# Start-up and layer switch: K weights loaded and split in two halves, with the start-up order rearranged

A Trainium2 kernel in raw Bass, reviewed for correctness before it was run.

## The reference

~~~python
import numpy as np
import jax
import jax.numpy as jnp
def _softmax(x, axis=-1):
    return jax.nn.softmax(x, axis=axis)
def _gelu(x):
    return jax.nn.gelu(x, approximate=True)
def _silu(x):
    return jax.nn.silu(x)
def _sigmoid(x):
    return jax.nn.sigmoid(x)
def _layernorm(x, axis=-1, eps=1e-05):
    m = jnp.mean(x, axis=axis, keepdims=True)
    v = jnp.var(x, axis=axis, keepdims=True)
    return (x - m) / jnp.sqrt(v + eps)
def _scatter_add(tgt, idx, src, axis=0):
    return tgt.at[idx].add(src)
def _segment_sum(src, seg, n):
    return jax.ops.segment_sum(src, seg, n)
kernel_name = 'mk_adj_resnorm_d2_adj_r2_d81ae5'
def setup_inputs(seed: int=0):
    np.random.seed(seed)
    _w = jnp.asarray
    def _rec_inputs():
        import jax
        import jax.numpy as jnp
        _gk = jax.random.key(seed)
        x = -0.000125 + 0.9999 * jax.random.normal(jax.random.fold_in(_gk, 1), (128, 64, 512), jnp.float32)
        _w = (1.0 + jnp.arange(64, dtype=jnp.float32)) ** (-0.5)
        _w = _w / _w.mean()
        _pij = jnp.clip(0.125 * _w[:, None] * _w[None, :], 0.0, 1.0)
        _a = jax.random.uniform(jax.random.fold_in(_gk, 2), (64, 64)) < _pij
        adj = _a.astype(jnp.int32)
        return (x, adj)
    x, adj = _rec_inputs()
    def _L0_gnn_setup():
        import jax, jax.numpy as jnp
        import numpy as np
        B, N, E, H = (64, 256, 512, 16)
        DH = E // H
        key = jax.random.key(seed)
        ks = jax.random.split(key, 5)
        x = jax.random.normal(ks[0], (B, N, E), dtype=jnp.float32)
        Wqkv = jax.random.normal(ks[1], (E, 3 * E), dtype=jnp.float32) * 0.02
        bqkv = jnp.zeros((3 * E,), dtype=jnp.float32)
        Wproj = jax.random.normal(ks[2], (E, E), dtype=jnp.float32) * 0.02
        bproj = jnp.zeros((E,), dtype=jnp.float32)
        adj = jax.random.randint(ks[3], (N, N), 0, 2, dtype=jnp.int32)
        return {'x': x, 'Wqkv': Wqkv, 'bqkv': bqkv, 'Wproj': Wproj, 'bproj': bproj, 'adj': adj}
    _L0_gnn_all = _L0_gnn_setup()
    _L0_gnn_in = {k: v for k, v in _L0_gnn_all.items() if k in ('Wqkv', 'bqkv', 'Wproj', 'bproj')}
    del _L0_gnn_all
    def _L1_gnn_setup():
        import jax, jax.numpy as jnp
        import numpy as np
        B, N, E, H = (64, 256, 512, 16)
        DH = E // H
        key = jax.random.key(seed)
        ks = jax.random.split(key, 5)
        x = jax.random.normal(ks[0], (B, N, E), dtype=jnp.float32)
        Wqkv = jax.random.normal(ks[1], (E, 3 * E), dtype=jnp.float32) * 0.02
        bqkv = jnp.zeros((3 * E,), dtype=jnp.float32)
        Wproj = jax.random.normal(ks[2], (E, E), dtype=jnp.float32) * 0.02
        bproj = jnp.zeros((E,), dtype=jnp.float32)
        adj = jax.random.randint(ks[3], (N, N), 0, 2, dtype=jnp.int32)
        return {'x': x, 'Wqkv': Wqkv, 'bqkv': bqkv, 'Wproj': Wproj, 'bproj': bproj, 'adj': adj}
    _L1_gnn_all = _L1_gnn_setup()
    _L1_gnn_in = {k: v for k, v in _L1_gnn_all.items() if k in ('Wqkv', 'bqkv', 'Wproj', 'bproj')}
    del _L1_gnn_all
    return {'x': x, 'adj': adj, 'L0_gnn_Wqkv': _L0_gnn_in['Wqkv'], 'L0_gnn_bqkv': _L0_gnn_in['bqkv'], 'L0_gnn_Wproj': _L0_gnn_in['Wproj'], 'L0_gnn_bproj': _L0_gnn_in['bproj'], 'L1_gnn_Wqkv': _L1_gnn_in['Wqkv'], 'L1_gnn_bqkv': _L1_gnn_in['bqkv'], 'L1_gnn_Wproj': _L1_gnn_in['Wproj'], 'L1_gnn_bproj': _L1_gnn_in['bproj']}
def reference(x, adj, L0_gnn_Wqkv, L0_gnn_bqkv, L0_gnn_Wproj, L0_gnn_bproj, L1_gnn_Wqkv, L1_gnn_bqkv, L1_gnn_Wproj, L1_gnn_bproj):
    import jax
    import jax.numpy as jnp
    def _L0_gnn_ref(x, Wqkv, bqkv, Wproj, bproj, adj):
        import jax, jax.numpy as jnp
        import numpy as np
        B, N, E, H = (64, 256, 512, 16)
        DH = E // H
        b, n, e = x.shape
        h, dh = (H, e // H)
        qkv = (x @ Wqkv + bqkv).reshape(b, n, 3, h, dh)
        qkv = jnp.transpose(qkv, (2, 0, 3, 1, 4))
        q, k, v = (qkv[0], qkv[1], qkv[2])
        mask = adj + jnp.eye(n, dtype=adj.dtype) > 0
        scale = 1.0 / jnp.sqrt(jnp.asarray(dh, dtype=x.dtype))
        scores = jnp.einsum('bhnd,bhmd->bhnm', q, k) * scale
        scores = jnp.where(mask[None, None], scores, jnp.finfo(scores.dtype).min)
        attn = jax.nn.softmax(scores, axis=-1)
        y = jnp.einsum('bhnm,bhmd->bhnd', attn, v)
        y = jnp.transpose(y, (0, 2, 1, 3)).reshape(b, n, e)
        return y @ Wproj + bproj
    def _L1_gnn_ref(x, Wqkv, bqkv, Wproj, bproj, adj):
        import jax, jax.numpy as jnp
        import numpy as np
        B, N, E, H = (64, 256, 512, 16)
        DH = E // H
        b, n, e = x.shape
        h, dh = (H, e // H)
        qkv = (x @ Wqkv + bqkv).reshape(b, n, 3, h, dh)
        qkv = jnp.transpose(qkv, (2, 0, 3, 1, 4))
        q, k, v = (qkv[0], qkv[1], qkv[2])
        mask = adj + jnp.eye(n, dtype=adj.dtype) > 0
        scale = 1.0 / jnp.sqrt(jnp.asarray(dh, dtype=x.dtype))
        scores = jnp.einsum('bhnd,bhmd->bhnm', q, k) * scale
        scores = jnp.where(mask[None, None], scores, jnp.finfo(scores.dtype).min)
        attn = jax.nn.softmax(scores, axis=-1)
        y = jnp.einsum('bhnm,bhmd->bhnd', attn, v)
        y = jnp.transpose(y, (0, 2, 1, 3)).reshape(b, n, e)
        return y @ Wproj + bproj
    x = _layernorm(x + _L0_gnn_ref(x, L0_gnn_Wqkv, L0_gnn_bqkv, L0_gnn_Wproj, L0_gnn_bproj, adj), axis=-1)
    x = _layernorm(x + _L1_gnn_ref(x, L1_gnn_Wqkv, L1_gnn_bqkv, L1_gnn_Wproj, L1_gnn_bproj, adj), axis=-1)
    return x
_drawn_inputs = setup_inputs
def setup_inputs(seed=0):
    import zlib
    import numpy as np
    out = dict(_drawn_inputs(seed))
    spreads = {'L0_gnn_bqkv': (0.0, 0.1),
     'L0_gnn_bproj': (0.0, 0.1),
     'L1_gnn_bqkv': (0.0, 0.1),
     'L1_gnn_bproj': (0.0, 0.1)}
    factors = {}
    for name, (base, spread) in spreads.items():
        noise = np.random.default_rng([zlib.crc32(name.encode()), seed]).standard_normal(out[name].shape)
        drawn = base * np.exp(spread * noise) if base else spread * noise
        out[name] = jnp.asarray(drawn.astype(out[name].dtype))
    for name, factor in factors.items():
        out[name] = (out[name] * factor).astype(out[name].dtype)
    return out
~~~

## The kernel before

This version passed the check below.

~~~python
import numpy as np
import concourse.bass as bass
from concourse import mybir
from contextlib import ExitStack
FP32 = mybir.dt.float32
FP32R = mybir.dt.float32r
INT32 = mybir.dt.int32
ALU = mybir.AluOpType
ACT = mybir.ActivationFunctionType
AX = mybir.AxisListType
GRAPHS, NODES, E, H = 128, 64, 512, 16
DH = E // H
P = 128
LAYERS = 2
Q = 32
PAIRS = GRAPHS * NODES // P
GROUP = 4
TOK = GROUP * P
KT = E // P
HG = P // DH
HALVES = NODES // Q
SLOTS = LAYERS * PAIRS
AHEAD = 2 * GROUP
LOAD = AHEAD + 2
X_RING = 4
UNROLL = 2 * GROUP
LOOPS = PAIRS // UNROLL - 1
TILES = 2 * KT
QKA = [[2], [4], [6], []]
QKM = [[], [], [7], []]
QKB = [[3], [5], [], [TILES, TILES + 1]]
SCALE = float(DH) ** -0.5
EPS = 1e-5
MASKED = 3.0e38
LOADED = 16
def gnn_kernel(nc, x, x_t, adj, ident, eye, weights, out):
    ctx = ExitStack()
    with ctx:
        def sb(name, shape, dt=FP32):
            return ctx.enter_context(nc.sbuf_tensor(name, shape, dt))
        def pb(name, shape):
            return ctx.enter_context(nc.psum_tensor(name, shape, FP32))
        def sem(name):
            return ctx.enter_context(nc.semaphore(name))
        hidden = nc.dram_tensor("hidden", [PAIRS * P, E], FP32, kind="Internal").ap()
        sources = [x, hidden]
        t_sources = [x_t, hidden]
        targets = [hidden, out]
        w_stage = sb("w_stage", [P, KT, 2 * E])
        wqk_h = sb("wqk_h", [P, KT, 2 * E], FP32R)
        wqk_l = sb("wqk_l", [P, KT, 2 * E], FP32R)
        wv_h = sb("wv_h", [P, KT, E], FP32R)
        wv_l = sb("wv_l", [P, KT, E], FP32R)
        wp_h = sb("wp_h", [P, KT, E], FP32R)
        wp_l = sb("wp_l", [P, KT, E], FP32R)
        b_qk = sb("b_qk", [P, LAYERS, TILES])
        b_v = sb("b_v", [P, LAYERS, E])
        b_p = sb("b_p", [P, LAYERS, E])
        idn = sb("idn", [P, P])
        adj_i = sb("adj_i", [P, NODES], INT32)
        eye_s = sb("eye_s", [P, NODES])
        mask = sb("mask", [P, NODES])
        minus_half = sb("minus_half", [P, 1])
        x_in = [sb(f"x_in{b}", [P, E]) for b in range(4)]
        xt_h = [sb(f"xt_h{b}", [P, KT, TOK], FP32R) for b in range(2)]
        xt_l = [sb(f"xt_l{b}", [P, KT, TOK], FP32R) for b in range(2)]
        q_t = [sb(f"q_t{b}", [P, KT, TOK]) for b in range(2)]
        k_t = [sb(f"k_t{b}", [P, KT, TOK]) for b in range(2)]
        k_x = sb("k_x", [P, KT, HG, P])
        v_s = [sb(f"v_s{b}", [P, E]) for b in range(2)]
        t_s = sb("t_s", [P, H * NODES])
        e_s = [sb(f"e_s{b}", [P, H * NODES]) for b in range(2)]
        p_t = sb("p_t", [P, H, 2, NODES])
        y_h = sb("y_h", [P, E], FP32R)
        y_l = sb("y_l", [P, E], FP32R)
        x_res = [sb(f"x_res{b}", [P, E]) for b in range(2)]
        z_out = [sb(f"z_out{b}", [P, E]) for b in range(2)]
        red = sb("red", [P, H * HALVES])
        red_x = sb("red_x", [P, H * HALVES])
        row_max = sb("row_max", [P, H])
        row_sum = sb("row_sum", [P, H * HALVES])
        row_inv = sb("row_inv", [P, H * HALVES])
        stats = sb("stats", [P, 6])
        mean_var = sb("mean_var", [P, 2])
        var_eps = sb("var_eps", [P, 1])
        minus_mean = sb("minus_mean", [P, 1])
        rstd = sb("rstd", [P, 1])
        ps_s = pb("ps_s", [P, H * NODES])
        ps_qk = [pb(f"ps_qk{b}", [P, TOK]) for b in range(2)]
        ps_v = pb("ps_v", [P, E])
        ps_t = pb("ps_t", [P, KT * P])
        ps_y = pb("ps_y", [P, E])
        ps_z = pb("ps_z", [P, E])
        ident_in = sem("ident_in")
        const_in = sem("const_in")
        bias_in = sem("bias_in")
        bias_qk_in = sem("bias_qk_in")
        wk_in = sem("wk_in")
        wq_in = sem("wq_in")
        w_rest_in = sem("w_rest_in")
        x_loaded = [sem(f"x_loaded{b}") for b in range(4)]
        res_loaded = [sem(f"res_loaded{b}") for b in range(2)]
        stored = [sem(f"stored{b}") for b in range(2)]
        zeroed = sem("zeroed")
        mask_step = sem("mask_step")
        w_high = sem("w_high")
        wk_low = sem("wk_low")
        wq_low = sem("wq_low")
        wv_low = sem("wv_low")
        wp_low = sem("wp_low")
        qk_done = sem("qk_done")
        v_done = sem("v_done")
        t_done = sem("t_done")
        s_done = sem("s_done")
        pv_done = sem("pv_done")
        proj_done = sem("proj_done")
        qk_kept = sem("qk_kept")
        xh_kept = sem("xh_kept")
        xt_kept = sem("xt_kept")
        kx_built = sem("kx_built")
        v_kept = sem("v_kept")
        masked = sem("masked")
        dve_step = sem("dve_step")
        shifted = sem("shifted")
        exp_done = sem("exp_done")
        inv_ready = sem("inv_ready")
        normed = sem("normed")
        pt_ready = sem("pt_ready")
        yh_kept = sem("yh_kept")
        yl_kept = sem("yl_kept")
        xb_ready = sem("xb_ready")
        z_ready = sem("z_ready")
        var_ready = sem("var_ready")
        pool_step = sem("pool_step")
        out_ready = sem("out_ready")
        V_CREDIT = YL_CREDIT = Z_CREDIT = 1
        SOFTMAX_STEPS = 4
        POOL_STEPS = 3
        W_HIGHS = 5
        Q_COLS, K_COLS = slice(0, E), slice(E, 2 * E)
        K_HALVES = [slice(E, E + E // 2), slice(E + E // 2, 2 * E)]
        class Slot:
            def __init__(self, layer, j, k):
                self.layer, self.j, self.k = layer, j, k
                self.p = k % GROUP
                self.last = not isinstance(j, int) or layer * PAIRS + UNROLL * j + k
                self.fixed = isinstance(j, int)
            def count(self, plus=0, each=1):
                return self.j * (UNROLL * each) + each * (self.layer * PAIRS + self.k + plus)
            def ring(self, plus, size, more=0):
                c = (self.layer * PAIRS + self.k + plus) // size + 1 + more
                return self.j * (UNROLL // size * LOADED) + LOADED * c
            def tiles(self, t):
                g = (self.layer * PAIRS + self.k) // GROUP + 1
                return self.j * (UNROLL // GROUP * TILES) + TILES * g + t + 1
            def tile_pair(self, t):
                return GROUP * (1 + t // TILES) - self.p
            def has(self, plus):
                return not self.fixed or self.count(plus) < SLOTS
            def pair(self, plus):
                m = self.layer * PAIRS + self.k + plus
                if self.fixed:
                    m += UNROLL * self.j
                    return m // PAIRS, (m % PAIRS) * P
                return self.layer, self.j * (UNROLL * P) + (self.k + plus) * P
        def run_slots(eng, slot, between=None, loops=LOOPS):
            for layer in range(LAYERS):
                with eng.Fori(0, loops) as j:
                    for k in range(UNROLL):
                        slot(Slot(layer, j, k))
                for j in range(loops, PAIRS // UNROLL):
                    for k in range(UNROLL):
                        slot(Slot(layer, j, k))
                if between is not None and layer + 1 < LAYERS:
                    between(layer + 1)
        def v_ahead(s, plus):
            return not s.has(GROUP + plus)
        def wait_qk_split(eng, layer):
            eng.wait_ge(wk_low, 2 * (layer + 1))
            eng.wait_ge(wq_low, layer + 1)
        block = ctx.enter_context(nc.Block())
        passed = sem("passed")
        CONSTS = 3 * LOADED
        @block.sync
        def _(sp):
            def load_x(layer, row, b):
                sp.dma_start(x_in[b][:], t_sources[layer][bass.ds(row, P), :]).then_inc(x_loaded[b], LOADED)
            def load_w_k(layer):
                w = weights[layer][0].rearrange("(t p) n -> p t n", p=P)
                sp.dma_start(w_stage[:, :, K_COLS], w[:, :, E:2 * E]).then_inc(wk_in, LOADED)
            def load_w_q(layer):
                w = weights[layer][0].rearrange("(t p) n -> p t n", p=P)
                sp.dma_start(w_stage[:, :, Q_COLS], w[:, :, 0:E]).then_inc(wq_in, LOADED)
            def load_w_rest(layer):
                w = weights[layer][0].rearrange("(t p) n -> p t n", p=P)
                wp = weights[layer][2].rearrange("(t p) n -> p t n", p=P)
                sp.dma_start(w_stage[:, :, 0:E], w[:, :, 2 * E:3 * E]).then_inc(w_rest_in, LOADED)
                sp.dma_start(w_stage[:, :, E:2 * E], wp).then_inc(w_rest_in, LOADED)
            sp.sem_inc(stored[0], LOADED)
            sp.sem_inc(stored[1], LOADED)
            for m in range(4):
                load_x(0, m * P, m)
            load_w_k(0)
            load_w_q(0)
            with nc.allow_non_contiguous_dma(reason="biases by partition, once"):
                for layer in range(LAYERS):
                    b = weights[layer][1][0:2 * E].rearrange("(t p) -> p t", p=P)
                    sp.dma_start(b_qk[:, layer, :], b).then_inc(bias_qk_in, LOADED)
            for m in range(4, 8):
                sp.wait_ge(xt_kept, m - 3)
                load_x(0, m * P, m % 4)
            sp.dma_start(eye_s[:], eye).then_inc(const_in, LOADED)
            for b in range(2):
                sp.dma_start(adj_i[b * NODES:(b + 1) * NODES, :], adj).then_inc(const_in, LOADED)
            for layer in range(LAYERS):
                b = weights[layer][1][2 * E:3 * E]
                sp.dma_start(b_v[:, layer, :], b.unsqueeze(0).to_broadcast([P, E])).then_inc(bias_in, LOADED)
                sp.dma_start(b_p[:, layer, :], weights[layer][3].unsqueeze(0).to_broadcast([P, E])).then_inc(bias_in, LOADED)
            sp.dma_start(x_res[0][:], sources[0][0:P, :]).then_inc(res_loaded[0], LOADED)
            sp.dma_start(idn[:], ident).then_inc(ident_in, LOADED)
            for m in range(8, LOAD):
                sp.wait_ge(xt_kept, m - 3)
                load_x(0, m * P, m % 4)
            wait_qk_split(sp, 0)
            load_w_rest(0)
            def slot(s):
                if s.fixed and s.j == LOOPS and s.layer + 1 < LAYERS and s.k == 0:
                    sp.wait_ge(wv_low, s.layer + 1)
                    sp.wait_ge(wp_low, s.layer + 1)
                    load_w_k(s.layer + 1)
                    load_w_q(s.layer + 1)
                if s.has(LOAD):
                    sp.wait_ge(xt_kept, s.count(LOAD - 3))
                    sp.sem_inc(passed, 1)
                    layer, row = s.pair(LOAD)
                    if layer > 0:
                        sp.wait_ge(stored[s.k % 2], s.ring(LOAD - PAIRS, 2, 1))
                        sp.sem_inc(passed, 1)
                    load_x(layer, row, (s.k + LOAD) % 4)
                if s.has(1):
                    sp.wait_ge(out_ready, s.count(0) + Z_CREDIT)
                    sp.sem_inc(passed, 1)
                    layer, row = s.pair(1)
                    if layer > 0:
                        sp.wait_ge(stored[(s.k + 1) % 2], s.ring(1 - PAIRS, 2, 1))
                        sp.sem_inc(passed, 1)
                    sp.dma_start(x_res[(s.k + 1) % 2][:], sources[layer][bass.ds(row, P), :]
                                 ).then_inc(res_loaded[(s.k + 1) % 2], LOADED)
                sp.wait_ge(out_ready, s.count(1) + Z_CREDIT)
                sp.sem_inc(passed, 1)
                layer, row = s.pair(0)
                sp.dma_start(targets[layer][bass.ds(row, P), :], z_out[s.k % 2][:]
                             ).then_inc(stored[s.k % 2], LOADED)
                if s.fixed and s.j == LOOPS and s.layer + 1 < LAYERS and s.k == GROUP:
                    wait_qk_split(sp, s.layer + 1)
                    load_w_rest(s.layer + 1)
            run_slots(sp, slot, loops=LOOPS - 1)
            for b in range(2):
                sp.wait_ge(stored[b], LOADED * (SLOTS // 2 + 1))
        @block.tensor
        def _(pe):
            def dense(ps, lhs_h, lhs_l, rhs_h, rhs_l):
                for t in range(KT):
                    nc.tensor.matmul(ps, lhs_l(t), rhs_h(t), start=(t == 0), stop=False)
                    nc.tensor.matmul(ps, lhs_h(t), rhs_l(t), start=False, stop=False)
                    last = nc.tensor.matmul(ps, lhs_h(t), rhs_h(t), start=False, stop=(t == KT - 1))
                return last
            def transpose_x(b):
                for t in range(KT):
                    last = nc.tensor.transpose(ps_t[:, t * P:(t + 1) * P], x_in[b][:, t * P:(t + 1) * P], idn[:])
                last.then_inc(t_done, 1)
            def qk_tile(t, par, count):
                par, t = (par + t // TILES) % 2, t % TILES
                c0 = E + t * P if t < KT else (t - KT) * P
                if isinstance(count, int) and count <= 2:
                    pass
                else:
                    pe.wait_ge(qk_kept, count - 2)
                dense(ps_qk[t % 2][:],
                      lambda r: wqk_h[:, r, c0:c0 + P], lambda r: wqk_l[:, r, c0:c0 + P],
                      lambda r: xt_h[par][:, r, :], lambda r: xt_l[par][:, r, :]).then_inc(qk_done, 1)
            def scores(par, p):
                for g in range(KT):
                    for b in range(2):
                        for nh in range(HALVES):
                            r, n0 = Q * (HALVES * b + nh), p * P + b * NODES + nh * Q
                            last = nc.tensor.matmul(
                                ps_s[r:r + Q, g * HG * NODES:(g + 1) * HG * NODES].rearrange("p (h m) -> p h m", h=HG),
                                q_t[par][:, g, n0:n0 + Q], k_x[:, g, :, b * NODES:(b + 1) * NODES],
                                start=True, stop=True)
                last.then_inc(s_done, 1)
            pe.wait_ge(xt_kept, GROUP)
            for t in range(TILES):
                if t == 0:
                    pe.wait_ge(wk_low, 1)
                if t == KT // 2:
                    pe.wait_ge(wk_low, 2)
                if t == KT:
                    pe.wait_ge(wq_low, 1)
                qk_tile(t, 0, t + 1)
            pe.wait_ge(qk_kept, TILES)
            pe.wait_ge(kx_built, 1)
            scores(0, 0)
            pe.wait_ge(xt_kept, AHEAD)
            qk_tile(TILES, 0, TILES + 1)
            pe.wait_ge(kx_built, 2)
            pe.wait_ge(masked, 1)
            scores(0, 1)
            qk_tile(TILES + 1, 0, TILES + 2)
            def next_tiles(s, tiles):
                for t in tiles:
                    if s.has(s.tile_pair(t)):
                        if t == TILES:
                            pe.wait_ge(xt_kept, s.count(AHEAD + 1))
                            if s.fixed and s.k < GROUP and s.layer + 1 < LAYERS:
                                pe.wait_ge(wk_low, 2 * s.layer + 3)
                        if t == KT // 2 and s.fixed and s.k == GROUP and s.layer + 1 < LAYERS:
                            pe.wait_ge(wk_low, 2 * s.layer + 4)
                        if t == KT and s.fixed and s.k > GROUP and s.layer + 1 < LAYERS:
                            pe.wait_ge(wq_low, s.layer + 2)
                        qk_tile(t, 1 - (s.k // GROUP) % 2, s.tiles(t))
            def next_scores(s):
                if s.has(2):
                    if s.p == GROUP - 2:
                        pe.wait_ge(qk_kept, s.tiles(TILES - 1))
                    pe.wait_ge(kx_built, s.count(3))
                    pe.wait_ge(masked, s.count(2))
                    scores(((s.k + 2) // GROUP) % 2, (s.k + 2) % GROUP)
            def values(s, plus):
                par, p = ((s.k + plus) // GROUP) % 2, (s.k + plus) % GROUP
                tok = slice(p * P, p * P + P)
                pe.wait_ge(v_kept, s.count(plus) + V_CREDIT)
                dense(ps_v[:],
                      lambda r: xt_h[par][:, r, tok], lambda r: xt_l[par][:, r, tok],
                      lambda r: wv_h[:, r, :], lambda r: wv_l[:, r, :]).then_inc(v_done, 1)
            def slot(s):
                next_tiles(s, QKA[s.p])
                if s.k == 0:
                    pe.wait_ge(wv_low, s.layer + 1)
                if not v_ahead(s, 0):
                    values(s, 0)
                next_tiles(s, QKM[s.p])
                if s.has(AHEAD) and s.pair(AHEAD)[0] > 0:
                    pe.wait_ge(ident_in, LOADED)
                    pe.wait_ge(x_loaded[s.k % 4], s.ring(AHEAD, 4))
                    pe.wait_ge(xt_kept, s.count(AHEAD))
                    transpose_x(s.k % 4)
                late = bool(QKM[s.p])
                if not late:
                    next_scores(s)
                pe.wait_ge(v_kept, s.count(1) + V_CREDIT)
                pe.wait_ge(pt_ready, s.count(1))
                pe.wait_ge(yl_kept, s.count(0) + YL_CREDIT)
                for g in range(KT):
                    for hh in range(HG):
                        h = HG * g + hh
                        last = nc.tensor.matmul(ps_y[DH * hh:DH * hh + DH, g * P:(g + 1) * P],
                                                v_s[s.k % 2][:, DH * h:DH * h + DH],
                                                p_t[:, h, :, :].rearrange("p b n -> p (b n)"),
                                                start=True, stop=True)
                last.then_inc(pv_done, 1)
                if late:
                    next_scores(s)
                next_tiles(s, QKB[s.p])
                if s.has(1) and v_ahead(s, 1):
                    values(s, 1)
                if s.k == 0:
                    pe.wait_ge(wp_low, s.layer + 1)
                pe.wait_ge(yl_kept, s.count(1) + YL_CREDIT)
                pe.wait_ge(z_ready, s.count(0) + Z_CREDIT)
                dense(ps_z[:],
                      lambda r: y_h[:, r * P:(r + 1) * P], lambda r: y_l[:, r * P:(r + 1) * P],
                      lambda r: wp_h[:, r, :], lambda r: wp_l[:, r, :]).then_inc(proj_done, 1)
            run_slots(pe, slot)
        @block.scalar
        def _(act):
            def keep_qk(t, par, layer, count):
                par, t = (par + t // TILES) % 2, t % TILES
                act.wait_ge(qk_done, count)
                c = (t + KT) % TILES
                dst = k_t[par][:, t, :] if t < KT else q_t[par][:, t - KT, :]
                nc.scalar.activation(dst, ps_qk[t % 2][:], ACT.Identity,
                                     bias=b_qk[:, layer, c:c + 1]).then_inc(qk_kept, 1)
            def keep_xh(par, p, src):
                nc.scalar.copy(xt_h[par][:, :, p * P:(p + 1) * P],
                               src[:].rearrange("p (t c) -> p t c", t=KT)).then_inc(xh_kept, 1)
            def build_kx(par, p):
                for hh in range(HG):
                    rows = slice(DH * hh, DH * hh + DH)
                    last = nc.scalar.copy(k_x[rows, :, hh, :], k_t[par][rows, :, p * P:(p + 1) * P])
                last.then_inc(kx_built, 1)
            def exp(b, halves=(0, 1)):
                t = t_s[:].rearrange("p (h c m) -> p h c m", h=H, c=HALVES)
                e = e_s[b][:].rearrange("p (h c m) -> p h c m", h=H, c=HALVES)
                for g in halves:
                    for nh in range(HALVES):
                        for mh in range(HALVES):
                            r_n, r_m = Q * (HALVES * g + nh), Q * (HALVES * g + mh)
                            last = nc.scalar.activation(e[r_m:r_m + Q, :, nh, :], t[r_n:r_n + Q, :, mh, :],
                                                        ACT.Exp, scale=SCALE)
                if g:
                    last.then_inc(exp_done, 1)
            def split_w_k(layer):
                act.wait_ge(wk_in, LOADED * (layer + 1))
                for cols in K_HALVES:
                    nc.scalar.copy(wqk_h[:, :, cols], w_stage[:, :, cols]).then_inc(w_high, 1)
            def split_w_q(layer):
                act.wait_ge(wq_in, LOADED * (layer + 1))
                nc.scalar.copy(wqk_h[:, :, Q_COLS], w_stage[:, :, Q_COLS]).then_inc(w_high, 1)
            def split_w_v(layer):
                act.wait_ge(w_rest_in, 2 * LOADED * (layer + 1))
                nc.scalar.copy(wv_h[:], w_stage[:, :, 0:E]).then_inc(w_high, 1)
            def split_w_proj(layer):
                if layer:
                    act.wait_ge(proj_done, PAIRS * layer)
                nc.scalar.copy(wp_h[:], w_stage[:, :, E:2 * E]).then_inc(w_high, 1)
            for m in range(GROUP):
                act.wait_ge(x_loaded[m], LOADED)
                keep_xh(0, m, x_in[m])
            split_w_k(0)
            split_w_q(0)
            act.wait_ge(bias_qk_in, LAYERS * LOADED)
            for t in range(TILES):
                keep_qk(t, 0, 0, t + 1)
                if t == KT - 1:
                    for m in range(GROUP, AHEAD):
                        act.wait_ge(x_loaded[m % 4], 2 * LOADED)
                        keep_xh(1, m - GROUP, x_in[m % 4])
                if t == KT:
                    act.wait_ge(qk_kept, KT)
                    act.wait_ge(zeroed, 1)
                    build_kx(0, 0)
                if t == TILES - 2:
                    split_w_v(0)
            split_w_proj(0)
            act.wait_ge(s_done, 1)
            build_kx(0, 1)
            keep_qk(TILES, 0, 0, TILES + 1)
            act.wait_ge(shifted, 1)
            exp(0)
            act.wait_ge(s_done, 2)
            build_kx(0, 2)
            keep_qk(TILES + 1, 0, 0, TILES + 2)
            act.wait_ge(shifted, 2)
            exp(1)
            def keep_next_xh(s, plus):
                k = s.k + plus
                if s.pair(AHEAD + plus)[0] > 0:
                    act.wait_ge(t_done, s.count(AHEAD + plus + 1 - PAIRS))
                    keep_xh((k // GROUP) % 2, k % GROUP, ps_t)
                else:
                    act.wait_ge(v_done, s.count(plus + 1))
                    act.wait_ge(x_loaded[k % 4], s.ring(AHEAD + plus, 4))
                    keep_xh((k // GROUP) % 2, k % GROUP, x_in[k % 4])
            def keep_tiles(s, tiles):
                for t in tiles:
                    if s.has(s.tile_pair(t)):
                        keep_qk(t, 1 - (s.k // GROUP) % 2, s.pair(s.tile_pair(t))[0], s.tiles(t))
            def slot(s):
                switch = s.fixed and s.j == LOOPS and s.layer + 1 < LAYERS
                keep_tiles(s, QKA[s.p])
                keep_tiles(s, QKM[s.p])
                if switch and s.k == GROUP - 2:
                    act.wait_ge(qk_done, TILES * PAIRS // GROUP * (s.layer + 1))
                    split_w_k(s.layer + 1)
                if s.has(AHEAD) and s.p != GROUP - 1:
                    keep_next_xh(s, 0)
                if switch and s.k == UNROLL - 1:
                    act.wait_ge(v_done, PAIRS * (s.layer + 1))
                    split_w_v(s.layer + 1)
                act.wait_ge(pv_done, s.count(1))
                nc.scalar.copy(y_h[:], ps_y[:]).then_inc(yh_kept, 1)
                if s.has(3):
                    act.wait_ge(s_done, s.count(3))
                    if s.p == GROUP - 3:
                        act.wait_ge(qk_kept, s.tiles(KT - 1))
                    build_kx(((s.k + 3) // GROUP) % 2, (s.k + 3) % GROUP)
                if switch and s.k == GROUP - 1:
                    split_w_q(s.layer + 1)
                keep_tiles(s, QKB[s.p])
                if s.has(2):
                    act.wait_ge(shifted, s.count(3))
                    exp(s.k % 2, (0,))
                    if s.p == GROUP - 2 and s.has(AHEAD + 1):
                        keep_next_xh(s, 1)
                    exp(s.k % 2, (1,))
            run_slots(act, slot, between=split_w_proj)
        @block.vector
        def _(dve):
            def across_halves(steps):
                dve.wait_ge(dve_step, steps + 1)
                for qd in range(4):
                    o = qd ^ 1
                    last = nc.vector.tensor_copy(red_x[Q * qd:Q * qd + Q, :], red[Q * o:Q * o + Q, :])
                last.then_inc(dve_step, 1)
                dve.wait_ge(dve_step, steps + 2)
                nc.vector.tensor_tensor(row_sum[:], red[:], red_x[:], ALU.add).then_inc(dve_step, 1)
                dve.wait_ge(dve_step, steps + 3)
            def add_mask():
                nc.vector.tensor_tensor(t_s[:].rearrange("p (h c) -> p h c", h=H),
                                        ps_s[:].rearrange("p (h c) -> p h c", h=H),
                                        mask[:].unsqueeze(1).to_broadcast([P, H, NODES]),
                                        ALU.add).then_inc(masked, 1)
            def subtract_max(count, steps):
                t = t_s[:].rearrange("p (h c) -> p h c", h=H)
                dve.wait_ge(masked, count)
                nc.vector.reduce_max(row_max[:], t, axis=AX.X).then_inc(dve_step, 1)
                dve.wait_ge(dve_step, steps + 1)
                nc.vector.tensor_tensor(t, t, row_max[:].unsqueeze(2).to_broadcast([P, H, NODES]),
                                        ALU.subtract).then_inc(shifted, 1)
            def invert_sum(b, steps):
                nc.vector.reduce_sum(red[:], e_s[b][:].rearrange("p (c m) -> p c m", m=Q), axis=AX.X).then_inc(dve_step, 1)
                across_halves(steps)
                nc.vector.reciprocal(row_inv[:], row_sum[:]).then_inc(inv_ready, 1)
            def transpose_p(b):
                for g in range(2):
                    rows = slice(NODES * g, NODES * g + NODES)
                    last = nc.vector.transpose(p_t[rows, :, g, :],
                                               e_s[b][rows, :].rearrange("p (h c) -> p h c", h=H))
                last.then_inc(pt_ready, 1)
            def keep_xl(par, p, src):
                cols = slice(p * P, (p + 1) * P)
                nc.vector.tensor_tensor(xt_l[par][:, :, cols], src[:].rearrange("p (t c) -> p t c", t=KT),
                                        xt_h[par][:, :, cols].bitcast(FP32), ALU.subtract).then_inc(xt_kept, 1)
            def low_part(low, stage, high):
                return nc.vector.tensor_tensor(low, stage, high.bitcast(FP32), ALU.subtract)
            dve.sem_inc(v_kept, V_CREDIT)
            dve.sem_inc(yl_kept, YL_CREDIT)
            dve.sem_inc(z_ready, Z_CREDIT)
            nc.vector.memset(k_x[:], 0.0).then_inc(zeroed, 1)
            nc.vector.memset(minus_half[:], -0.5).then_inc(mask_step, 1)
            for b in range(2):
                nc.vector.memset(p_t[NODES * b:NODES * b + NODES, :, 1 - b, :], 0.0).then_inc(mask_step, 1)
            for m in range(AHEAD):
                if m == GROUP:
                    for i, cols in enumerate(K_HALVES):
                        dve.wait_ge(w_high, i + 1)
                        low_part(wqk_l[:, :, cols], w_stage[:, :, cols], wqk_h[:, :, cols]).then_inc(wk_low, 1)
                dve.wait_ge(xh_kept, m + 1)
                keep_xl(m // GROUP, m % GROUP, x_in[m % 4])
            dve.wait_ge(const_in, CONSTS)
            nc.vector.tensor_tensor(mask[:], adj_i[:], eye_s[:], ALU.add).then_inc(mask_step, 1)
            dve.wait_ge(mask_step, 4)
            nc.vector.tensor_scalar(mask[:], mask[:], 0.0, -1.0, ALU.is_gt, ALU.add).then_inc(mask_step, 1)
            dve.wait_ge(mask_step, 5)
            nc.vector.tensor_scalar(mask[:], mask[:], MASKED, None, ALU.mult).then_inc(mask_step, 1)
            dve.wait_ge(mask_step, 6)
            dve.wait_ge(s_done, 1)
            add_mask()
            subtract_max(1, 0)
            dve.wait_ge(w_high, W_HIGHS)
            low_part(wp_l[:], w_stage[:, :, E:2 * E], wp_h[:]).then_inc(wp_low, 1)
            dve.wait_ge(bias_in, 2 * LAYERS * LOADED)
            dve.wait_ge(exp_done, 1)
            invert_sum(0, 1)
            dve.wait_ge(s_done, 2)
            add_mask()
            subtract_max(2, SOFTMAX_STEPS)
            dve.wait_ge(normed, 1)
            transpose_p(0)
            def keep_next_xl(s, plus):
                k = s.k + plus
                dve.wait_ge(xh_kept, s.count(AHEAD + plus + 1))
                keep_xl((k // GROUP) % 2, k % GROUP, ps_t if s.pair(AHEAD + plus)[0] > 0 else x_in[k % 4])
            def v_early(s, plus):
                return (s.k + plus) % GROUP == GROUP - 1 or v_ahead(s, plus)
            def keep_v(s, plus):
                dve.wait_ge(v_done, s.count(plus + 1))
                nc.vector.tensor_tensor(v_s[(s.k + plus) % 2][:], ps_v[:], b_v[:, s.layer, :], ALU.add).then_inc(v_kept, 1)
            def slot(s):
                b = s.k % 2
                steps = s.count(1, SOFTMAX_STEPS) + 1
                if not v_early(s, 0):
                    keep_v(s, 0)
                if s.has(1) and QKM[s.p]:
                    dve.wait_ge(exp_done, s.count(2))
                    invert_sum(1 - b, steps)
                if s.has(AHEAD) and s.p != GROUP - 1:
                    keep_next_xl(s, 0)
                if s.has(1) and not QKM[s.p]:
                    dve.wait_ge(exp_done, s.count(2))
                    invert_sum(1 - b, steps)
                dve.wait_ge(yh_kept, s.count(1))
                nc.vector.tensor_tensor(y_l[:], ps_y[:], y_h[:].bitcast(FP32), ALU.subtract).then_inc(yl_kept, 1)
                if s.has(2):
                    dve.wait_ge(s_done, s.count(3))
                    add_mask()
                    subtract_max(s.count(3), steps + 3)
                if s.has(1) and v_ahead(s, 1):
                    keep_v(s, 1)
                if s.has(1):
                    dve.wait_ge(normed, s.count(2))
                    dve.wait_ge(pv_done, s.count(1))
                    transpose_p(1 - b)
                if s.has(1) and v_early(s, 1) and not v_ahead(s, 1):
                    keep_v(s, 1)
                if s.p == GROUP - 2 and s.has(AHEAD + 1):
                    keep_next_xl(s, 1)
                dve.wait_ge(proj_done, s.count(1))
                dve.wait_ge(xb_ready, s.count(1))
                nc.vector.tensor_tensor(x_res[b][:], ps_z[:], x_res[b][:], ALU.add).then_inc(z_ready, 1)
                dve.wait_ge(z_ready, s.count(1) + Z_CREDIT)
                nc.vector.bn_stats(stats[:], x_res[b][:]).then_inc(var_ready, 1)
                dve.wait_ge(var_ready, s.count(0, 2) + 1)
                dve.sem_inc(passed, 1)
                nc.vector.bn_aggr(mean_var[:], stats[:]).then_inc(var_ready, 1)
            run_slots(dve, slot)
        @block.gpsimd
        def _(pool):
            def normalise(b):
                e = e_s[b][:].rearrange("p (c m) -> p c m", m=Q)
                nc.gpsimd.tensor_tensor(e, e, row_inv[:].unsqueeze(2).to_broadcast([P, H * HALVES, Q]),
                                        ALU.mult).then_inc(normed, 1)
            def low_part(low, stage, high):
                return nc.gpsimd.tensor_tensor(low, stage, high.bitcast(FP32), ALU.subtract)
            def split_k_low(layer):
                for i, cols in enumerate(K_HALVES):
                    pool.wait_ge(w_high, W_HIGHS * layer + i + 1)
                    low_part(wqk_l[:, :, cols], w_stage[:, :, cols], wqk_h[:, :, cols]).then_inc(wk_low, 1)
            def split_q_low(layer):
                pool.wait_ge(w_high, W_HIGHS * layer + 3)
                low_part(wqk_l[:, :, Q_COLS], w_stage[:, :, Q_COLS], wqk_h[:, :, Q_COLS]).then_inc(wq_low, 1)
            def split_v_low(layer):
                pool.wait_ge(w_high, W_HIGHS * layer + 4)
                low_part(wv_l[:], w_stage[:, :, 0:E], wv_h[:]).then_inc(wv_low, 1)
            pool.sem_inc(out_ready, Z_CREDIT)
            split_q_low(0)
            pool.wait_ge(bias_in, 2 * LAYERS * LOADED)
            pool.wait_ge(mask_step, 1)
            split_v_low(0)
            pool.wait_ge(inv_ready, 1)
            normalise(0)
            def slot(s):
                b = s.k % 2
                pool.wait_ge(res_loaded[b], s.ring(0, 2))
                nc.gpsimd.tensor_tensor(x_res[b][:], x_res[b][:], b_p[:, s.layer, :], ALU.add).then_inc(xb_ready, 1)
                if s.fixed and s.k == GROUP - 1 and s.layer + 1 < LAYERS:
                    split_q_low(s.layer + 1)
                if s.fixed and s.k == UNROLL - 1 and s.layer + 1 < LAYERS:
                    split_v_low(s.layer + 1)
                if s.has(1):
                    pool.wait_ge(inv_ready, s.count(2))
                    normalise(1 - b)
                if s.fixed and s.k == GROUP - 2 and s.layer + 1 < LAYERS:
                    split_k_low(s.layer + 1)
                pool.wait_ge(var_ready, s.count(1, 2))
                pool.sem_inc(passed, 1)
                nc.gpsimd.tensor_scalar(var_eps[:], mean_var[:, 1:2], EPS, None, ALU.add).then_inc(pool_step, 1)
                nc.gpsimd.tensor_scalar(minus_mean[:], mean_var[:, 0:1], -1.0, None, ALU.mult).then_inc(pool_step, 1)
                pool.wait_ge(pool_step, s.count(0, POOL_STEPS) + 2)
                nc.gpsimd.tensor_tensor(rstd[:], var_eps[:], minus_half[:], ALU.pow).then_inc(pool_step, 1)
                pool.wait_ge(pool_step, s.count(0, POOL_STEPS) + 3)
                pool.wait_ge(stored[b], s.ring(-2, 2, 1))
                pool.sem_inc(passed, 1)
                nc.gpsimd.tensor_scalar(z_out[b][:], x_res[b][:], minus_mean[:], rstd[:],
                                        ALU.add, ALU.mult).then_inc(out_ready, 1)
                if s.fixed and s.k == UNROLL - 1 and s.layer + 1 < LAYERS:
                    pool.wait_ge(w_high, W_HIGHS * (s.layer + 2))
                    low_part(wp_l[:], w_stage[:, :, E:2 * E], wp_h[:]).then_inc(wp_low, 1)
            run_slots(pool, slot)
def kernel(x, adj, L0_gnn_Wqkv, L0_gnn_bqkv, L0_gnn_Wproj, L0_gnn_bproj,
           L1_gnn_Wqkv, L1_gnn_bqkv, L1_gnn_Wproj, L1_gnn_bproj):
    import concourse.bacc as bacc
    from concourse.bass_utils import run_bass_kernel_spmd
    nc = bacc.Bacc("TRN2", target_bir_lowering=False, num_devices=1)
    arrays = {}
    def give(name, a):
        a = np.ascontiguousarray(a)
        arrays[name] = a
        return nc.dram_tensor(name, a.shape, mybir.dt.from_np(a.dtype), kind="ExternalInput").ap()
    args = [
        give("x", np.asarray(x).reshape(GRAPHS * NODES, E)),
        give("x_t", np.asarray(x).reshape(PAIRS, P, KT, P).transpose(0, 3, 2, 1).reshape(PAIRS * P, E)),
        give("adj", np.asarray(adj)),
        give("ident", np.eye(P, dtype=np.float32)),
        give("eye", np.tile(np.eye(NODES, dtype=np.float32), (P // NODES, 1))),
        [[give("wqkv0", L0_gnn_Wqkv), give("bqkv0", L0_gnn_bqkv), give("wproj0", L0_gnn_Wproj), give("bproj0", L0_gnn_bproj)],
         [give("wqkv1", L1_gnn_Wqkv), give("bqkv1", L1_gnn_bqkv), give("wproj1", L1_gnn_Wproj), give("bproj1", L1_gnn_bproj)]],
    ]
    out = nc.dram_tensor("out", [GRAPHS * NODES, E], FP32, kind="ExternalOutput").ap()
    gnn_kernel(nc, *args, out)
    result = run_bass_kernel_spmd(nc, [arrays], core_ids=[0])
    return result.results[0]["out"].reshape(GRAPHS, NODES, E)
~~~

## The change

The change brings the first useful weights on chip sooner. The K columns of the QKV weight are loaded as two half-width DMAs, and the first is issued ahead of the x tiles, so that ScalarE and VectorE can split that half into high and low parts while the rest is still arriving. The second x group is split before the first QK tiles are evacuated, and the V and projection weights are requested ahead of x tiles 8 and 9. The layer switch uses the same half-wise load and split.

~~~diff
--- before.py
+++ after.py
@@ -136,9 +136,9 @@
         V_CREDIT = YL_CREDIT = Z_CREDIT = 1
         SOFTMAX_STEPS = 4
         POOL_STEPS = 3
         W_HIGHS = 5
-        Q_COLS, K_COLS = slice(0, E), slice(E, 2 * E)
+        Q_COLS = slice(0, E)
         K_HALVES = [slice(E, E + E // 2), slice(E + E // 2, 2 * E)]
         class Slot:
             def __init__(self, layer, j, k):
                 self.layer, self.j, self.k = layer, j, k
@@ -184,11 +184,12 @@
         @block.sync
         def _(sp):
             def load_x(layer, row, b):
                 sp.dma_start(x_in[b][:], t_sources[layer][bass.ds(row, P), :]).then_inc(x_loaded[b], LOADED)
-            def load_w_k(layer):
+            def load_w_k(layer, half):
                 w = weights[layer][0].rearrange("(t p) n -> p t n", p=P)
-                sp.dma_start(w_stage[:, :, K_COLS], w[:, :, E:2 * E]).then_inc(wk_in, LOADED)
+                cols = K_HALVES[half]
+                sp.dma_start(w_stage[:, :, cols], w[:, :, cols]).then_inc(wk_in, LOADED)
             def load_w_q(layer):
                 w = weights[layer][0].rearrange("(t p) n -> p t n", p=P)
                 sp.dma_start(w_stage[:, :, Q_COLS], w[:, :, 0:E]).then_inc(wq_in, LOADED)
             def load_w_rest(layer):
@@ -197,11 +198,12 @@
                 sp.dma_start(w_stage[:, :, 0:E], w[:, :, 2 * E:3 * E]).then_inc(w_rest_in, LOADED)
                 sp.dma_start(w_stage[:, :, E:2 * E], wp).then_inc(w_rest_in, LOADED)
             sp.sem_inc(stored[0], LOADED)
             sp.sem_inc(stored[1], LOADED)
+            load_w_k(0, 0)
             for m in range(4):
                 load_x(0, m * P, m)
-            load_w_k(0)
+            load_w_k(0, 1)
             load_w_q(0)
             with nc.allow_non_contiguous_dma(reason="biases by partition, once"):
                 for layer in range(LAYERS):
                     b = weights[layer][1][0:2 * E].rearrange("(t p) -> p t", p=P)
@@ -217,18 +219,19 @@
                 sp.dma_start(b_v[:, layer, :], b.unsqueeze(0).to_broadcast([P, E])).then_inc(bias_in, LOADED)
                 sp.dma_start(b_p[:, layer, :], weights[layer][3].unsqueeze(0).to_broadcast([P, E])).then_inc(bias_in, LOADED)
             sp.dma_start(x_res[0][:], sources[0][0:P, :]).then_inc(res_loaded[0], LOADED)
             sp.dma_start(idn[:], ident).then_inc(ident_in, LOADED)
+            wait_qk_split(sp, 0)
+            load_w_rest(0)
             for m in range(8, LOAD):
                 sp.wait_ge(xt_kept, m - 3)
                 load_x(0, m * P, m % 4)
-            wait_qk_split(sp, 0)
-            load_w_rest(0)
             def slot(s):
                 if s.fixed and s.j == LOOPS and s.layer + 1 < LAYERS and s.k == 0:
                     sp.wait_ge(wv_low, s.layer + 1)
                     sp.wait_ge(wp_low, s.layer + 1)
-                    load_w_k(s.layer + 1)
+                    for half in range(2):
+                        load_w_k(s.layer + 1, half)
                     load_w_q(s.layer + 1)
                 if s.has(LOAD):
                     sp.wait_ge(xt_kept, s.count(LOAD - 3))
                     sp.sem_inc(passed, 1)
@@ -399,12 +402,12 @@
                             last = nc.scalar.activation(e[r_m:r_m + Q, :, nh, :], t[r_n:r_n + Q, :, mh, :],
                                                         ACT.Exp, scale=SCALE)
                 if g:
                     last.then_inc(exp_done, 1)
-            def split_w_k(layer):
-                act.wait_ge(wk_in, LOADED * (layer + 1))
-                for cols in K_HALVES:
-                    nc.scalar.copy(wqk_h[:, :, cols], w_stage[:, :, cols]).then_inc(w_high, 1)
+            def split_w_k(layer, half):
+                cols = K_HALVES[half]
+                act.wait_ge(wk_in, LOADED * (2 * layer + 1 + half))
+                nc.scalar.copy(wqk_h[:, :, cols], w_stage[:, :, cols]).then_inc(w_high, 1)
             def split_w_q(layer):
                 act.wait_ge(wq_in, LOADED * (layer + 1))
                 nc.scalar.copy(wqk_h[:, :, Q_COLS], w_stage[:, :, Q_COLS]).then_inc(w_high, 1)
             def split_w_v(layer):
@@ -413,20 +416,20 @@
             def split_w_proj(layer):
                 if layer:
                     act.wait_ge(proj_done, PAIRS * layer)
                 nc.scalar.copy(wp_h[:], w_stage[:, :, E:2 * E]).then_inc(w_high, 1)
+            split_w_k(0, 0)
             for m in range(GROUP):
                 act.wait_ge(x_loaded[m], LOADED)
                 keep_xh(0, m, x_in[m])
-            split_w_k(0)
+            split_w_k(0, 1)
             split_w_q(0)
+            for m in range(GROUP, AHEAD):
+                act.wait_ge(x_loaded[m % 4], 2 * LOADED)
+                keep_xh(1, m - GROUP, x_in[m % 4])
             act.wait_ge(bias_qk_in, LAYERS * LOADED)
             for t in range(TILES):
                 keep_qk(t, 0, 0, t + 1)
-                if t == KT - 1:
-                    for m in range(GROUP, AHEAD):
-                        act.wait_ge(x_loaded[m % 4], 2 * LOADED)
-                        keep_xh(1, m - GROUP, x_in[m % 4])
                 if t == KT:
                     act.wait_ge(qk_kept, KT)
                     act.wait_ge(zeroed, 1)
                     build_kx(0, 0)
@@ -461,9 +464,10 @@
                 keep_tiles(s, QKA[s.p])
                 keep_tiles(s, QKM[s.p])
                 if switch and s.k == GROUP - 2:
                     act.wait_ge(qk_done, TILES * PAIRS // GROUP * (s.layer + 1))
-                    split_w_k(s.layer + 1)
+                    for half in range(2):
+                        split_w_k(s.layer + 1, half)
                 if s.has(AHEAD) and s.p != GROUP - 1:
                     keep_next_xh(s, 0)
                 if switch and s.k == UNROLL - 1:
                     act.wait_ge(v_done, PAIRS * (s.layer + 1))
@@ -531,12 +535,13 @@
             nc.vector.memset(minus_half[:], -0.5).then_inc(mask_step, 1)
             for b in range(2):
                 nc.vector.memset(p_t[NODES * b:NODES * b + NODES, :, 1 - b, :], 0.0).then_inc(mask_step, 1)
             for m in range(AHEAD):
-                if m == GROUP:
-                    for i, cols in enumerate(K_HALVES):
-                        dve.wait_ge(w_high, i + 1)
-                        low_part(wqk_l[:, :, cols], w_stage[:, :, cols], wqk_h[:, :, cols]).then_inc(wk_low, 1)
+                if m in (0, GROUP):
+                    half = m // GROUP
+                    cols = K_HALVES[half]
+                    dve.wait_ge(w_high, half + 1)
+                    low_part(wqk_l[:, :, cols], w_stage[:, :, cols], wqk_h[:, :, cols]).then_inc(wk_low, 1)
                 dve.wait_ge(xh_kept, m + 1)
                 keep_xl(m // GROUP, m % GROUP, x_in[m % 4])
             dve.wait_ge(const_in, CONSTS)
             nc.vector.tensor_tensor(mask[:], adj_i[:], eye_s[:], ALU.add).then_inc(mask_step, 1)
~~~

## The check

The check is the build for the chip, then a run in the instruction-level simulator with its race detector on. The run must end, and the outputs must be finite and agree with the reference within bounds. The ways it can end:

A. it passes
B. a data race: two accesses to the same memory (SBUF, PSUM or DRAM) that nothing orders, a PSUM bank conflict among them
C. a semaphore race: a wait that different increments can meet, or an increment or clear that is not ordered with a wait and can change what the wait sees
D. deadlock or hang: instructions wait on each other for ever, whether the build finds the cycle, the simulator stops, or the run times out
E. NaN or inf turns up in an output or on the way
F. wrong values: finite, but they differ from the reference by more than the check allows
G. a read of memory that was never written or still holds another tile's data, or an access out of bounds
H. the build refuses the kernel: no space, an operand or instruction that the hardware rules do not allow, or a check of the builder such as low-precision accumulation
I. the chip stops the program with an error

## The review, before the run

**K halves and `wk_in`: least trust.** `load_w_k(layer, half)` writes `w_stage[:, :, cols]` and ends in `.then_inc(wk_in, LOADED)` for both halves. SP issues `load_w_k(0, 0)`, four x loads and `load_w_k(0, 1)` with no wait between them, so both K transfers can be in flight together.

ScalarE then runs `act.wait_ge(wk_in, LOADED * (2 * layer + 1 + half))`. The thresholds are 16 and 32 for layer 0, and 48 and 64 for layer 1.

- Thresholds 32 and 64 need every increment issued so far, so they are sound.
- Threshold 16 is meant to say that half 0 has landed. Half 1 also adds 16 to the same semaphore, and nothing orders its increments after half 0's. Either DMA, or a mixture such as 10 + 6, satisfies the wait.
- Threshold 48 has the same defect. At the switch `for half in range(2): load_w_k(s.layer + 1, half)` issues both back to back from a base of 32.

Sharing the SP queue does not help. The Trainium skill's "DMA: Bandwidth & Descriptors" page says completion is not FIFO per issuing engine. It asks for one semaphore per in-flight slot, because a later DMA's engine increments can fill an earlier DMA's count.

If the wait passes early, `nc.scalar.copy(wqk_h[:, :, cols], w_stage[:, :, cols])` reads columns still being written. In a timed run the earlier and equally large half 0 probably lands first, so values may come out right. The race detector judges order, not luck.

The earlier version avoids this everywhere:
- `wk_in` received one DMA per layer.
- `wq_in` is a separate semaphore.
- `const_in`, `bias_in`, `bias_qk_in` and `w_rest_in` are waited on only at the total of all DMAs issued.
- Each `x_loaded[b]` and `stored[b]` has at most one DMA in flight.

**Deadlock at start-up: none found.**
- ScalarE splits K half 0, x 0..3, K half 1, Q, then x 4..7.
- VectorE needs `w_high` 1 before its m=0 tile and 2 before m=4.
- SP's loads of x 4..7 need `xt_kept` 1..4, which VectorE reaches before m=4.
- `wait_qk_split(sp, 0)` needs `wk_low` 2 and `wq_low` 1. These come from VectorE at m=4 and GpSimd after `w_high` 3, and neither depends on x 8 or 9.
- ScalarE's x 4..7 depend on loads issued before that wait.

**`w_high` numbering: safe.** The order is still K0, K1, Q, V, projection, five per layer. `W_HIGHS * layer + i + 1`, `+ 3` and `+ 4` remain correct.

**Reuse of `w_stage`: safe.** In layer 0 `load_w_rest` follows `wait_qk_split`, and the low parts it waits for follow the high parts. At the switch the K load follows `wv_low` and `wp_low`.

**PE gates: safe.** `wk_low` 1 still covers K tiles 0 and 1, and `wk_low` 2 covers tiles 2 and 3. `pe.wait_ge(xt_kept, GROUP)` now comes after VectorE's first K half.

**x buffers: safe.** Moving `keep_xh(1, ...)` earlier only writes the unused `xt_h[1]`. x 8 and 9 still wait for `xt_kept` 5 and 6.

**Indices and shapes: safe.** `K_HALVES` gives columns 512..767 and 768..1023 in both the weight and the stage, in contiguous runs of 256 floats. No SBUF or PSUM is added.

**Numerics and uninitialised reads: safe.** The arithmetic is unchanged, and every column is written before use once the waits mean what they intend.

The expected first failure is the check on the `wk_in` wait at 16. A report on the `w_stage` bytes themselves is the nearest alternative.

Chances: A 10%, B 7%, C 78%, D 2%, E 0.5%, F 1%, G 1%, H 0.5%, I 0%.

Forecast: C

## The result

The version failed with a semaphore race.

~~~text
SemaphoreRace: Activation (I-4064) waits for semaphore $104 wk_in >= 16, which can be met by SP (I-54) (incremented it to 16) and also by SP (I-59) (incremented it to 32): on hardware the wait may pass after either.
~~~

## The repair

A later version passed the same check. Against the failing version:

~~~diff
--- before.py
+++ after.py
@@ -95,7 +95,7 @@
         const_in = sem("const_in")
         bias_in = sem("bias_in")
         bias_qk_in = sem("bias_qk_in")
-        wk_in = sem("wk_in")
+        wk_in = [sem(f"wk_in{half}") for half in range(2)]
         wq_in = sem("wq_in")
         w_rest_in = sem("w_rest_in")
         x_loaded = [sem(f"x_loaded{b}") for b in range(4)]
@@ -188,7 +188,7 @@
             def load_w_k(layer, half):
                 w = weights[layer][0].rearrange("(t p) n -> p t n", p=P)
                 cols = K_HALVES[half]
-                sp.dma_start(w_stage[:, :, cols], w[:, :, cols]).then_inc(wk_in, LOADED)
+                sp.dma_start(w_stage[:, :, cols], w[:, :, cols]).then_inc(wk_in[half], LOADED)
             def load_w_q(layer):
                 w = weights[layer][0].rearrange("(t p) n -> p t n", p=P)
                 sp.dma_start(w_stage[:, :, Q_COLS], w[:, :, 0:E]).then_inc(wq_in, LOADED)
@@ -405,7 +405,7 @@
                     last.then_inc(exp_done, 1)
             def split_w_k(layer, half):
                 cols = K_HALVES[half]
-                act.wait_ge(wk_in, LOADED * (2 * layer + 1 + half))
+                act.wait_ge(wk_in[half], LOADED * (layer + 1))
                 nc.scalar.copy(wqk_h[:, :, cols], w_stage[:, :, cols]).then_inc(w_high, 1)
             def split_w_q(layer):
                 act.wait_ge(wq_in, LOADED * (layer + 1))
~~~

## Why

**The fault.** Both K-half loads count on one semaphore, and a wait partway through the count is meant to stand for the first load alone.

The increment is in `load_w_k(layer, half)`, which ends in `.then_inc(wk_in, LOADED)` whichever half it loads. The wait is in `split_w_k(layer, half)`: `act.wait_ge(wk_in, LOADED * (2 * layer + 1 + half))`. With `LOADED = 16` the thresholds are 16 and 32 in layer 0, and 48 and 64 in layer 1.

**How the message comes about.** SP issues `load_w_k(0, 0)`, then four `load_x(0, m * P, m)`, then `load_w_k(0, 1)`. The second K load is thus five DMAs after the first, which matches `SP (I-54)` and `SP (I-59)`. No wait stands between them, so both can be in flight.

ScalarE's first act is `split_w_k(0, 0)`, which waits for `wk_in` to reach 16. In the simulated order I-54 brought the value to 16 and I-59 to 32. Nothing forces that order, so I-59's 16 alone could satisfy the wait, as could a mixture of both DMAs' increments. The wait then does not establish that the columns `K_HALVES[0]` of `w_stage` have landed, yet the next line copies them into `wqk_h`.

The waits at 32 and 64 need every increment issued so far and are sound. By the same arithmetic 48 is as ambiguous as 16, since the switch issues both halves back to back from a base of 32. The message names only 16; a failure at 48 was not run.

In the version before the change one DMA per layer fed `wk_in`, and the waits at 16 and 32 each took the full count. The half-wise load turned one wait into two and left the semaphore single.

**The repair.** Three lines remove the fault together:
- `wk_in = [sem(f"wk_in{half}") for half in range(2)]` makes one semaphore per half.
- `.then_inc(wk_in[half], LOADED)` gives each DMA its own count.
- `act.wait_ge(wk_in[half], LOADED * (layer + 1))` waits for 16 in layer 0 and 32 in layer 1 on that half's count.

Each wait can now be met only by its own half's DMAs. The layer 1 load on the same semaphore cannot meet the layer 0 wait. SP issues it after `sp.wait_ge(wv_low, s.layer + 1)`, and `wv_low` follows ScalarE's `split_w_v(0)`, which stands after both layer 0 K waits in ScalarE's program.

This is a cure and not a silencing: the read of each half now depends on the completion of that half's transfer. The repair contains no other lines. It keeps the early first load, the earlier `keep_xh(1, ...)`, the earlier `load_w_rest(0)` and VectorE's split at `m in (0, GROUP)`, and it passed, so none of these by itself makes the check fail.

**What is not settled.** The run stopped at this report, so it does not show whether the copy would have read bytes that had not landed, or whether values would have differed.

## On a chip

Yes, it could do harm: the Trainium skill's "DMA: Bandwidth & Descriptors" page says that two DMAs in flight on one semaphore can satisfy an earlier DMA's count with the later one's engine completions, and that stale reads were observed this way on trn2. Here ScalarE could split K columns that have not arrived, giving wrong high parts of the K weights without an error. How often this would happen in this kernel is not shown: at start-up four x loads are issued between the two halves, and at the layer switch none.

## The review in hindsight

The review named the cause, the line and the letter. The deciding step was to list every increment that could be outstanding at each threshold instead of checking only that the totals matched: "The thresholds are 16 and 32 for layer 0, and 48 and 64 for layer 1", with 16 and 48 singled out as partial counts while two DMAs are in flight.

It also refused the argument that one issuing queue gives completion order. Comparing with `x_loaded[b]`, `wq_in` and the semaphores waited on only at their totals showed that the kernel already followed the rule the change broke.

The start-up reorderings it called safe are kept in the repaired version, which passed.

## What to carry to other kernels

When one DMA is split into several so that a consumer can start on the first piece, check whether the pieces still share a semaphore. A wait below the total of all increments that can be in flight does not say which transfer has landed, even when one queue issues them all. Give each piece that is waited on separately its own semaphore, or wait only for the full total. Then check that a later reuse of that semaphore cannot meet the earlier wait; here it is issued only after that wait has passed.
